# A change to a kernel

A Trainium2 kernel in raw Bass. Each change is traced through the code before it is run; then its result is given, and at the end why.

## The inputs

From the reference program:

~~~python
kernel_name = 'mk_conv_preact_d2_conv_nchw64_2e1203'
~~~

The reference program's inputs, by name, type and shape:

~~~text
x: float32 [8, 64, 256, 256]
L0_conv_weights1: float32 [64, 64, 32, 32]
L0_conv_weights2: float32 [64, 64, 32, 32]
L1_conv_Wq: float32 [64, 64]
L1_conv_bq: float32 [64]
L1_conv_Wk: float32 [64, 64]
L1_conv_bk: float32 [64]
L1_conv_Wv: float32 [64, 64]
L1_conv_bv: float32 [64]
L1_conv_Wo: float32 [8, 64]
L1_conv_bo: float32 [8]
~~~

## The kernel

This version passes the check below. Parts that the changes do not touch are left out, as marked.

~~~python
from contextlib import ExitStack
import concourse.bass as bass
import numpy as np
from concourse import mybir
F32 = mybir.dt.float32
I32 = mybir.dt.int32
U32 = mybir.dt.uint32
ALU = mybir.AluOpType
ACT = mybir.ActivationFunctionType
AX = mybir.AxisListType
P = 128
B, C, H, W = 8, 64, 256, 256
MODES = 32
KH = 2 * MODES
R = 4
GP = 512
J = GP // P
GROUPS = H * W // GP
GROUP_BITS = GROUPS.bit_length() - 1
NG = J * R
SEG = GROUPS // 4
TURN = 8
RX = 8
RR = 4
RP = 4
EPS = 1e-5
KV = 2 * C
QO = C + 2 * R
LAST = TURN - 1
HELPED = NG - 2
EARLY = J - 1
SPREAD = TURN - 1
PIECES = 4
C_DR = 0
C_DC = C_DR + 2 * KH
C_DH = C_DC + 2 * MODES
C_DW = C_DH + 2 * P
C_ID = C_DW + W
C_GX = C_ID + P
C_GY = C_GX + NG
C_GM = C_GY + GROUPS + TURN
C_END = C_GM + P
# ... lines 43 to 61 left out
    px = J * p[:, None] + np.arange(J)[None, :]
# ... lines 63 to 69 left out
def batches(eng, body):
    body(0, 0)
    with eng.Fori(0, (B - 2) // 2) as i:
        body(2 * i + 1, 1)
        body(2 * i + 2, 0)
    body(B - 1, 1)
def slots(eng, body, first=False, last=False, count=SEG):
    turns = count // TURN
    lo, hi = (1 if first else 0), (turns - 1 if last else turns)
    if first:
        for u in range(TURN):
            body(u, u)
    with eng.Fori(lo, hi) as t:
        for u in range(TURN):
            body(TURN * t + u, u)
    if last:
        for u in range(TURN):
            body(TURN * (turns - 1) + u, u)
def uses(s, u, ring):
    return (s - u) // TURN * (TURN // ring) + u // ring + 1
def buffer_of(u):
    return RR if u == LAST else u % RR
# ... lines 92 to 100 left out
def reached(s, lag):
    return not isinstance(s, int) or s >= lag
def value(eng, v):
    return v if isinstance(v, int) else eng.to_reg(v)
def at_least(eng, sem, value):
    if isinstance(value, int) and value <= 0:
        return
    eng.wait_ge(sem, value)
def spectral_conv_and_sampled_attention(nc, x, w1, w2, Wq, bq, Wk, bk, Wv, bv, Wo, bo, consts, out):
    ctx = ExitStack()
    with ctx:
        def sb(name, shape, dt=F32):
            return ctx.enter_context(nc.sbuf_tensor(name, shape, dt))
        def sem(name):
            return ctx.enter_context(nc.semaphore(name))
        def sems(name, n):
            return [sem(f"{name}{i}") for i in range(n)]
        x1 = nc.dram_tensor("x1", (B * GROUPS, C, GP), F32, kind="Internal").ap()
        tab = [nc.dram_tensor(f"kv_rows{i}", (H * W, KV), F32, kind="Internal").ap() for i in range(2)]
        x_planes = x.rearrange("b c (p j) w -> (b c) p (j w)", j=2)
        out_v = out.rearrange("b c (s g) w -> b c s (g w)", s=GROUPS)
        w_modes = [w.rearrange("i o x y -> i o (x y)") for w in (w1, w2)]
        tab_v = [t.rearrange("(g p j) c -> g p (j c)", p=P, j=J) for t in tab]
# ... lines 124 to 128 left out
        ident = cst[:, C_ID:C_GX]
# ... lines 130 to 133 left out
        wb = sb("wb", [C + 1, 3, C + 1])
        wob = sb("wob", [2 * R, C + 1])
        woT = sb("woT", [C + 1, 2 * R])
        waug = sb("waug", [C + 1, KV + QO])
        norm = sb("norm", [C + 1, C + 1])
        wkv = sb("wkv", [C + 1, KV])
        wqo = sb("wqo", [C + 1, 2, QO])
        xg = sb("xg", [C + 1, RX, GP])
        qs = sb("qs", [P, RR, J * C])
        idx = sb("idx", [P, RR, NG], U32)
        pos = sb("pos", [P, 2, NG])
        posi = sb("posi", [P, 2, NG], I32)
        posr = sb("posr", [P, 2, NG])
        above = sb("above", [P, 2, NG])
        rows = sb("rows", [P, RR + 1, NG, KV])
        xe = sb("xe", [C + 1, GP])
        pose = sb("pose", [P, 2, 2])
        posei = sb("posei", [P, 2, 2], I32)
        poser = sb("poser", [P, 2, 2])
        abovee = sb("abovee", [P, 2, 2])
        idxe = sb("idxe", [P, 2])
        idxt = sb("idxt", [2, P], I32)
        prod = sb("prod", [P, NG, C])
        pv = prod
        ysum = sb("ysum", [P, J, C])
        score = sb("score", [P, NG])
        xa = sb("xa", [P, RP, 2, GP])
        T1 = sb("T1", [P, 2, KH, C])
# ... lines 162 to 166 left out
        x1o = sb("x1o", [P, 2, 2, GP])
        xd = sb("xd", [C + 1, 2, 4, GP])
        V = xd[0:MODES, :, :, :].rearrange("m a g f -> m (a g f)").rearrange("m (o h k) -> m o h k", o=C, h=2)
        kvs = sb("kvs", [P, 2, 4, J * KV])
        Us = kvs[:, 0, 0:2, 0:W]
        bn = sb("bn", [P, C, 6])
        bnv = bn[:, :, :].rearrange("p c (e k) -> p c e k", e=2)
        msq = sb("msq", [P, C, 2])
# ... lines 175 to 184 left out
        def bank(name):
            return ctx.enter_context(nc.psum_tensor(name, [P, 512], F32))
        ps_qo = [bank("ps_qo0"), bank("ps_qo1")]
        ps_y = bank("ps_y")
        ps_m = bank("ps_m")
        off_early = ps_qo[0][:, J * QO:J * QO + 2 * R]
        idx_early = ps_qo[1][0:2, J * QO:J * QO + P]
        ps_a = bank("ps_a")
        ps_b = [bank(f"ps_b{i}") for i in range(3)]
        PM_SUM, PM_GS, PM_MB, PM_W = 0, 4, 64, 128
        q = ps_a[:, 0:J * C]
        attn = ps_a[:, J * C:J * C + NG]
        consts_loaded = sem("consts_loaded")
        weights_loaded = sem("weights_loaded")
        memsets_done = sem("memsets_done")
# ... lines 200 to 203 left out
        q_copied = sem("q_copied")
# ... lines 205 to 214 left out
        score_ready = sem("score_ready")
        attn_ready = sem("attn_ready")
        q_staged = sem("q_staged")
        pv_done = sem("pv_done")
        y_summed = sem("y_summed")
        y_ready = sem("y_ready")
        out_ready = sem("out_ready")
# ... lines 222 to 240 left out
        x1_written = sem("x1_written")
        x1_stored = sems("x1_stored", 2)
        xd_loaded = sems("xd_loaded", 2)
        kv_ready = sem("kv_ready")
        kv_copied = sem("kv_copied")
        kv_stored = sems("kv_stored", 2)
        mean_raw = sem("mean_raw")
        stat_step = sem("stat_step")
        sums_ready = sem("sums_ready")
# ... lines 250 to 252 left out
        wn_ready = sem("wn_ready")
        wkvqo_ready = sem("wkvqo_ready")
        STAT_STEPS = 11
        def lead(eng):
            eng.wait_ge(consts_loaded, 16)
        def table_complete(eng, b):
            stored = value(eng, 16 * (SEG // 2) * (b + 1))
            lead(eng)
            for k in range(2):
                eng.wait_ge(kv_stored[k], stored)
        def take_rows(eng, engine, which, landed, G, u, par, piece=0, pieces=1):
            if u == 0:
                return
# ... lines 266 to 273 left out
                skip_runtime_bounds_check_because="the positions are clamped to the image")
            for k, pixel in enumerate(picked):
                p = a + k
                eng.dma_start(rows[p:p + 1, RR, HELPED + which, :], tab[par][bass.ds(pixel, 1), :]).then_inc(landed, 16)
        block = ctx.enter_context(nc.Block())
        @block.sync
        def _(sp):
# ... lines 281 to 294 left out
            def load_mixing(n, s, u):
                if u % 2 == 0:
                    at_least(sp, mixed, SEG * n + s - 2)
                    for half in range(2):
                        sp.dma_start(wm[C * half:C * (half + 1), u // 2 % 2, :, :],
                                     w_modes[half][:, :, bass.ds(MODES * s, 2 * MODES)]).then_inc(wm_loaded[u // 2 % 2], 16)
            def load_groups(n, s, u):
                at_least(sp, kv_ready, GROUPS * n + 4 * s - 4)
                sp.dma_start(xd[0:C, u % 2, :, :], x1[bass.ds(GROUPS * n + 4 * s, 4), :, :].rearrange("g c f -> c g f")
                             ).then_inc(xd_loaded[u % 2], 16)
            def x1_complete(n):
                for k in range(2):
# ... lines 307 to 365 left out
                def slot_d(s, u):
                    store_and_load(G0 + 3 * SEG + s, u)
                    if isinstance(s, int) and s == 0:
                        x1_complete(n)
                    load_groups(n, s, u)
                    help_gather(G0 + 3 * SEG + s, u)
# ... lines 372 to 381 left out
        def _(pool):
            def gather(G, u, par):
                ready, used = value(pool, G + 1), value(pool, G - RR + 1)
                lead(pool)
                pool.wait_ge(idx_ready, ready)
                at_least(pool, pv_done, used)
                v = buffer_of(u)
                for k in range(HELPED if u == LAST else NG):
                    nc.gpsimd.indirect_dma_start(
                        out=rows[:, v, k, :], out_offset=None, in_=tab[par],
                        in_offset=bass.IndirectOffsetOnAxis(ap=idx[:, u % RR, k:k + 1], axis=0),
                    ).then_inc(gathered[v][k * 2 // NG], 16)
            def batch(b, par):
                table_complete(pool, b)
                slots(pool, lambda s, u: gather(GROUPS * b + s, u, par),
                      first=isinstance(b, int) and b == 0, count=GROUPS)
            batches(pool, batch)
        @block.tensor
        def _(pe):
            mm_ = nc.tensor.matmul
            pe.wait_ge(consts_loaded, 16)
            def rowdct(n, s, u):
                k = SEG * n + s
                at_least(pe, t1_written, k - 1)
                at_least(pe, kv_copied, GROUPS * n)
                pe.wait_ge(xa_loaded[u % RP], 16 * (2 * SEG // RP * n + uses(s, u, RP)))
                T = ps_b[u % 2][:, 0:4 * KH].rearrange("w (v i k) -> w v i k", v=2, i=2)
                for v in range(2):
                    for i in range(2):
                        for j in range(2):
                            a = j * W + v * P
                            last = mm_(T[:, v, i, :], xa[:, u % RP, i, a:a + P], Dr[:, j, :], start=(j == 0), stop=(j == 1))
                last.then_inc(rowdct_done, 1)
# ... lines 415 to 466 left out
            def stage_c(n, s, u):
                if not is_end(s):
                    columns(n, s, u)
                if reached(s, 1):
                    planes(n, s - 1, (u - 1) % TURN)
            def kv(n, s, u):
                pe.wait_ge(xd_loaded[u % 2], 16 * (SEG // 2 * n + uses(s, u, 2)))
                for i in range(4):
                    at_least(pe, kv_copied, GROUPS * n + 4 * s + i - 1)
                    px = xd[:, u % 2, i, :].rearrange("c (p j) -> c j p", j=J)
                    for j in range(J):
                        last = mm_(ps_b[i % 2][:, KV * j:KV * (j + 1)], px[:, j, :], wkv[:, :], start=True, stop=True)
                    last.then_inc(kv_ready, 1)
            def statistic(f):
                pe.wait_ge(stat_step, STAT_STEPS * f + 5)
                for q in range(2):
                    last = mm_(ps_m[0:C, PM_SUM + q:PM_SUM + q + 1], st[:, C * q:C * (q + 1)], ones[:, 0:1],
                               start=True, stop=True)
                last.then_inc(sums_ready, 1)
                pe.wait_ge(stat_step, STAT_STEPS * f + 6)
                mm_(ps_m[:, PM_GS:PM_GS + 2], gmean, cs[:, :], start=True, stop=True).then_inc(sums_ready, 1)
            def spread_mean(n):
                pe.wait_ge(mean_spread, 2 * n + 1)
                mm_(ps_m[:, PM_MB:PM_MB + C], ones[0:C, :], meanc, start=True, stop=True).then_inc(mean_spread, 1)
            def normalised_weights(n):
                pe.wait_ge(norm_ready, 2 * (n + 1))
                mm_(ps_m[0:C + 1, PM_W:PM_W + KV + QO], norm[:, :], waug[:, :], start=True, stop=True).then_inc(wn_ready, 1)
            def front(G, u, par):
                at_least(pe, q_copied, G - 1)
                pe.wait_ge(xg_loaded[u], 16 * uses(G, u, RX))
                px = xg[:, u, :].rearrange("c (p j) -> c j p", j=J)
                for j in range(J):
                    last = mm_(ps_qo[u % 2][:, QO * j:QO * (j + 1)], px[:, j, :], wqo[:, par, :], start=True, stop=True)
                if u == 0:
                    loaded = value(pe, 2 * G + 16)
                    lead(pe)
                    pe.wait_ge(xe_loaded, loaded)
                    last = mm_(off_early, xe[:, :].rearrange("c (p j) -> c j p", j=J)[:, EARLY, :], wqo[:, par, C:QO],
                               start=True, stop=True)
                if u == 1:
                    ready = value(pe, (G - 1) // TURN + 1)
                    lead(pe)
                    pe.wait_ge(idxe_ready, ready)
                    last = nc.tensor.transpose(idx_early, idxe[:, :], ident)
                last.then_inc(qo_ready, 1)
            def finish(G, u):
                summed, written = value(pe, G + 1), value(pe, G)
                lead(pe)
                pe.wait_ge(y_summed, summed)
                at_least(pe, out_ready, written)
                for j in range(J):
                    last = nc.tensor.transpose(ps_y[0:C, P * j:P * (j + 1)], ysum[:, j, :], ident)
                last.then_inc(y_ready, 1)
            slots(pe, lambda s, u: rowdct(0, s, u), first=True)
            pe.wait_ge(weights_loaded, 16 * 8)
            pe.wait_ge(memsets_done, 11)
            for i in range(3):
                nc.tensor.transpose(ps_m[0:C + 1, C * i:C * (i + 1)], wb[0:C, i, :], ident[0:C, 0:C])
            nc.tensor.transpose(ps_m[0:C + 1, 3 * C:3 * C + 2 * R], wob[:, :], ident[0:2 * R, 0:2 * R]
# ... lines 526 to 534 left out
            stage_c(0, SEG, 0)
            statistic(1)
            normalised_weights(0)
            pe.wait_ge(wkvqo_ready, 2)
            front(0, 0, 0)
            slots(pe, lambda s, u: kv(0, s, u), first=True)
            def batch(b, par):
                n = b + 1
                G0 = GROUPS * b
                first = isinstance(b, int) and b == 0
                def main(G, u, wpar=par, has_next=True):
                    if has_next:
                        front(G + 1, (u + 1) % TURN, wpar)
                    if not isinstance(G, int) or G >= 2:
                        finish(G - 2, (u - 2) % TURN)
                if isinstance(b, int) and b == B - 1:
                    slots(pe, lambda s, u: main(G0 + s, u, has_next=not (isinstance(s, int) and s == GROUPS - 1)),
                          last=True, count=GROUPS)
                    return
                def slot_a(s, u):
                    main(G0 + s, u)
                    rowdct(n, s, u)
                def slot_b(s, u):
                    main(G0 + SEG + s, u)
                    stage_b(n, s, u)
                def slot_c(s, u):
                    main(G0 + 2 * SEG + s, u)
                    stage_c(n, s, u)
                def slot_d(s, u):
                    main(G0 + 3 * SEG + s, u, 1 - par if isinstance(s, int) and s == SEG - 1 else par)
                    kv(n, s, u)
                slots(pe, slot_a, first=first)
                statistic(2 * n)
                spread_mean(n)
                slots(pe, slot_b, first=True)
                stage_b(n, SEG, 0)
                slots(pe, slot_c, first=True)
                stage_c(n, SEG, 0)
                statistic(2 * n + 1)
                normalised_weights(n)
                ready = value(pe, 2 * (n + 1))
                lead(pe)
                pe.wait_ge(wkvqo_ready, ready)
                slots(pe, slot_d, last=True)
            batches(pe, batch)
            finish(B * GROUPS - 2, TURN - 2)
            finish(B * GROUPS - 1, TURN - 1)
        @block.vector
        def _(dve):
            v_ = nc.vector
            v_.memset(ones[:, :], 1.0).then_inc(memsets_done, 1)
            v_.memset(xg[C:C + 1, :, :], 1.0).then_inc(memsets_done, 1)
            v_.memset(xd[C:C + 1, :, :, :], 1.0).then_inc(memsets_done, 1)
            v_.memset(xe[C:C + 1, :], 1.0).then_inc(memsets_done, 1)
            v_.memset(norm[C:C + 1, 0:C], 0.0).then_inc(memsets_done, 1)
            v_.memset(norm[C:C + 1, C:C + 1], 1.0).then_inc(memsets_done, 1)
            v_.memset(wb[C:C + 1, :, 0:C], 0.0).then_inc(memsets_done, 1)
            v_.memset(wb[C:C + 1, :, C:C + 1], 1.0).then_inc(memsets_done, 1)
            v_.memset(idx[:, :, :], 0).then_inc(memsets_done, 1)
            v_.memset(xds[:, :, :, :], 0.0).then_inc(memsets_done, 1)
            v_.memset(Vs[:, :, :], 0.0).then_inc(memsets_done, 1)
            dve.wait_ge(memsets_done, 11)
            dve.wait_ge(consts_loaded, 16)
            def plane_statistics(n, s, phase, planes):
                for i in range(2):
# ... lines 600 to 626 left out
            def stage_c(n, s, u):
                if reached(s, 1):
                    add_planes(n, s - 1, (u - 1) % TURN)
            def keep_kv(n, s, u):
                at_least(dve, kv_stored[u % 2], 16 * (SEG // 2 * n + uses(s, u, 2) - 1))
                for i in range(4):
                    dve.wait_ge(kv_ready, GROUPS * n + 4 * s + i + 1)
                    v_.tensor_copy(kvs[:, u % 2, i, :], ps_b[i % 2][:, :]).then_inc(kv_copied, 1)
            def statistic(n, phase):
                f = STAT_STEPS * (2 * n + phase)
                dve.wait_ge(bn_done, 2 * SEG * (2 * n + phase + 1))
# ... lines 638 to 669 left out
            def normalisation(n):
                v_.tensor_scalar(norm[0:C, 0:C], ident[0:C, 0:C], rstd[0:C, 0:1], None, op0=ALU.mult)\
                    .then_inc(norm_ready, 1)
                v_.scalar_tensor_tensor(out=norm[0:C, C:C + 1], in0=gs[0:C, 0:1], scalar=-1.0, in1=rstd[0:C, :],
                                        op0=ALU.mult, op1=ALU.mult).then_inc(norm_ready, 1)
            def front(G, s, u):
                off = ps_qo[u % 2][:, 0:QO * J].rearrange("p (j q) -> p j q", j=J)[:, :, C:QO]\
                    .rearrange("p j (r a) -> p j r a", a=2)
                px = pos[:, 0, :].rearrange("p (j r) -> p j r", j=J)
                py = pos[:, 1, :].rearrange("p (j r) -> p j r", j=J)
# ... lines 680 to 719 left out
            def attend(G, u):
                v = buffer_of(u)
                for k in range(2):
                    columns = (HELPED if u == LAST else NG) - NG // 2 if k else NG // 2
                    dve.wait_ge(gathered[v][k], 16 * columns * buffer_uses(G, u))
                if u == LAST:
                    dve.wait_ge(rows_from_sp, 16 * P * ((G - LAST) // TURN + 1))
                    dve.wait_ge(rows_from_act, 16 * P * ((G - LAST) // TURN + 1))
                dve.wait_ge(q_staged, G + 1)
                q_px = q.rearrange("p (j c) -> p j c", j=J).unsqueeze(2).broadcast_to([P, J, R, C])
                v_.tensor_tensor(prod[:, :, :].rearrange("p (j r) c -> p j r c", j=J),
                                 rows[:, v, :, 0:C].rearrange("p (j r) c -> p j r c", j=J), q_px, op=ALU.mult)\
                    .then_inc(prod_done, 1)
                dve.wait_ge(prod_done, G + 1)
                v_.tensor_reduce(score[:, :], prod[:, :, :], axis=AX.X, op=ALU.add).then_inc(score_ready, 1)
                dve.wait_ge(attn_ready, G + 1)
                v_.tensor_tensor(pv[:, :, :], rows[:, v, :, C:KV],
                                 attn.unsqueeze(2).broadcast_to([P, NG, C]), op=ALU.mult).then_inc(pv_done, 1)
                dve.wait_ge(pv_done, G + 1)
                v_.tensor_reduce(ysum[:, :, :], pv[:, :, :].rearrange("p (j r) c -> p j c r", j=J), axis=AX.X, op=ALU.add)\
                    .then_inc(y_summed, 1)
            def finish(G, u):
                dve.wait_ge(y_ready, G + 1)
                x1_px = xg[0:C, u, :].rearrange("c (p j) -> c j p", j=J)
                v_.tensor_tensor(x1_px, ps_y[0:C, :].rearrange("c (j p) -> c j p", j=J), x1_px, op=ALU.add)\
                    .then_inc(out_ready, 1)
# ... lines 746 to 751 left out
            statistic(0, 1)
            normalisation(0)
            front(0, 0, 0)
            slots(dve, lambda s, u: keep_kv(0, s, u), first=True)
            def batch(b, par):
                n = b + 1
                G0 = GROUPS * b
                first = isinstance(b, int) and b == 0
                def main(s, u, prepare=None, has_next=True):
                    G = G0 + s
                    if has_next:
                        front(G + 1, s + 1, (u + 1) % TURN)
                    if prepare:
                        prepare()
                    if not isinstance(G, int) or G >= 2:
                        finish(G - 2, (u - 2) % TURN)
                    if not isinstance(G, int) or G >= 1:
                        attend(G - 1, (u - 1) % TURN)
                if isinstance(b, int) and b == B - 1:
# ... lines 771 to 773 left out
                def slot_a(s, u):
                    main(s, u, lambda: rowdct_statistics(n, s, u))
                def slot_b(s, u):
                    main(SEG + s, u, lambda: scale_spectrum(n, s, u))
                def slot_c(s, u):
                    main(2 * SEG + s, u, lambda: stage_c(n, s, u))
# ... lines 780 to 784 left out
                stage_c(n, SEG, 0)
                statistic(n, 1)
                normalisation(n)
                slots(dve, lambda s, u: main(3 * SEG + s, u, lambda: keep_kv(n, s, u)))
            batches(dve, batch)
            finish(B * GROUPS - 2, TURN - 2)
            attend(B * GROUPS - 1, TURN - 1)
            finish(B * GROUPS - 1, TURN - 1)
        @block.scalar
        def _(act):
            def copy(o, i):
                return nc.scalar.activation(o, i, ACT.Copy)
# ... lines 797 to 833 left out
                    keep_modes(n, SEG - 1)
            def stage_channels(n, s, u):
                k = SEG * n + s
                act.wait_ge(memsets_done, 11)
                at_least(act, u_ready, k)
                for i in range(2):
                    last = copy(Vs[MODES * i:MODES * (i + 1), i, :],
# ... lines 841 to 852 left out
            def stage_c(n, s, u, rows_piece=None):
                if not is_end(s):
                    stage_channels(n, s, u)
                if rows_piece:
                    rows_piece(0)
                if reached(s, 2):
                    store_x1(n, s - 2, (u - 2) % TURN)
                if rows_piece:
                    rows_piece(1)
                    rows_piece(2)
                if not is_end(s):
                    keep_columns(n, s, u)
                else:
                    store_x1(n, SEG - 1, TURN - 1)
            def before_c(n):
                act.wait_ge(v_written, SEG * (n + 1))
                for k in range(2):
                    at_least(act, kv_stored[k], 16 * (SEG // 2) * n)
            def keep_kv(n, s, u, par, rows_piece=None):
                if rows_piece:
                    for i in range(PIECES - 1):
                        rows_piece(i)
                act.wait_ge(kv_copied, GROUPS * n + 4 * s + 4)
                act.dma_start(tab_v[par][bass.ds(4 * s, 4), :, :].rearrange("g p f -> p g f"), kvs[:, u % 2, :, :])\
                    .then_inc(kv_stored[u % 2], 16)
            def deviation(n, phase):
                act.wait_ge(stat_step, STAT_STEPS * (2 * n + phase) + 10)
                nc.scalar.activation(std[:, :], vare[:, :], ACT.Sqrt).then_inc(std_ready, 1)
            def keep_weights(n, par):
                act.wait_ge(wn_ready, n + 1)
                copy(wkv[:, :], ps_m[0:C + 1, PM_W:PM_W + KV]).then_inc(wkvqo_ready, 1)
                copy(wqo[:, par, :], ps_m[0:C + 1, PM_W + KV:PM_W + KV + QO]).then_inc(wkvqo_ready, 1)
            def front(G, u):
                act.wait_ge(qo_ready, G + 1)
                act.wait_ge(pos_step, 7 * G + 2)
                if u == 0:
                    act.wait_ge(early_step, 7 * (G // TURN) + 2)
                if u == 1:
                    at_least(act, rows_from_sp, 16 * P * ((G - 1) // TURN))
                    at_least(act, rows_from_act, 16 * P * ((G - 1) // TURN))
                    copy(idxt[:, :], idx_early).then_inc(idxt_ready, 1)
                at_least(act, q_staged, G - RR + 1)
                copy(qs[:, u % RR, :].rearrange("p (j c) -> p j c", j=J),
                     ps_qo[u % 2][:, 0:QO * J].rearrange("p (j q) -> p j q", j=J)[:, :, 0:C]).then_inc(q_copied, 1)
            def attend(G, u, rows_piece=None):
                act.wait_ge(q_copied, G + 1)
                at_least(act, pv_done, G)
                copy(q, qs[:, u % RR, :]).then_inc(q_staged, 1)
                if rows_piece:
                    rows_piece(PIECES - 1)
                act.wait_ge(score_ready, G + 1)
                nc.scalar.activation(attn, score[:, :], ACT.Sigmoid, scale=float(C) ** -0.5)\
                    .then_inc(attn_ready, 1)
# ... lines 906 to 918 left out
            deviation(0, 1)
            keep_weights(0, 0)
            front(0, 0)
            slots(act, lambda s, u: keep_kv(0, s, u, 0), first=True)
            def batch(b, par):
                n = b + 1
                G0 = GROUPS * b
                first = isinstance(b, int) and b == 0
                def main(G, u, prepare=None, has_next=True):
                    def rows_piece(i):
                        take_rows(act, mybir.EngineType.Activation, 1, rows_from_act, G, u, par, i, PIECES)
                    if has_next:
                        front(G + 1, (u + 1) % TURN)
                    if prepare:
                        prepare(rows_piece)
                    else:
                        for i in range(PIECES - 1):
                            rows_piece(i)
                    if not isinstance(G, int) or G >= 1:
                        attend(G - 1, (u - 1) % TURN, rows_piece)
                table_complete(act, b)
                if isinstance(b, int) and b == B - 1:
# ... lines 941 to 943 left out
                def slot_a(s, u):
                    main(G0 + s, u, lambda rows_piece: keep_rowdct(n, s, u, rows_piece))
                def slot_b(s, u):
                    main(G0 + SEG + s, u, lambda rows_piece: stage_b(n, s, u, rows_piece))
                def slot_c(s, u):
                    main(G0 + 2 * SEG + s, u, lambda rows_piece: stage_c(n, s, u, rows_piece))
                def slot_d(s, u):
                    main(G0 + 3 * SEG + s, u, lambda rows_piece: keep_kv(n, s, u, 1 - par, rows_piece))
                slots(act, slot_a, first=first)
                deviation(n, 0)
                act.wait_ge(t1_adjusted, 2 * (n + 1))
# ... lines 955 to 961 left out
                slots(act, slot_d)
            batches(act, batch)
            attend(B * GROUPS - 1, TURN - 1)
_INS = ["x", "L0_conv_weights1", "L0_conv_weights2", "L1_conv_Wq", "L1_conv_bq", "L1_conv_Wk", "L1_conv_bk",
        "L1_conv_Wv", "L1_conv_bv", "L1_conv_Wo", "L1_conv_bo"]
def kernel(**inputs):
    import numpy as _np
# ... lines 969 to 974 left out
    for name, a in named:
        arrays[f"in_{name}"] = a
        args.append(nc.dram_tensor(f"in_{name}", a.shape, _mybir.dt.from_np(a.dtype), kind="ExternalInput").ap())
    args.append(nc.dram_tensor("out_x", (B, C, H, W), _mybir.dt.float32, kind="ExternalOutput").ap())
# ... lines 979 to 982 left out
~~~

## The check

Each version is built for the chip and then run in the instruction-level simulator with its race detector on. The run must end, and the outputs must be finite and agree with the reference within bounds. A version can fail by a data race, a semaphore race, a deadlock, NaN or inf, wrong values, a read of memory that it has not written, or a refusal by the build. The simulator fills memory that was never written with NaN and refuses most reads of bytes that still belong to an earlier tile.

## Change 1, to the kernel above

~~~diff
--- before.py
+++ after.py
@@ -24,8 +24,8 @@
 RR = 4
 RP = 4
 EPS = 1e-5
-KV = 2 * C
-QO = C + 2 * R
+CA = C + 1
+QO = CA + 2 * R
 LAST = TURN - 1
 HELPED = NG - 2
 EARLY = J - 1
@@ -116,7 +116,7 @@
         def sems(name, n):
             return [sem(f"{name}{i}") for i in range(n)]
         x1 = nc.dram_tensor("x1", (B * GROUPS, C, GP), F32, kind="Internal").ap()
-        tab = [nc.dram_tensor(f"kv_rows{i}", (H * W, KV), F32, kind="Internal").ap() for i in range(2)]
+        tab = [nc.dram_tensor(f"x1_rows{i}", (H * W, C), F32, kind="Internal").ap() for i in range(2)]
         x_planes = x.rearrange("b c (p j) w -> (b c) p (j w)", j=2)
         out_v = out.rearrange("b c (s g) w -> b c s (g w)", s=GROUPS)
         w_modes = [w.rearrange("i o x y -> i o (x y)") for w in (w1, w2)]
@@ -134,18 +134,20 @@
         wb = sb("wb", [C + 1, 3, C + 1])
         wob = sb("wob", [2 * R, C + 1])
         woT = sb("woT", [C + 1, 2 * R])
-        waug = sb("waug", [C + 1, KV + QO])
+        waug = sb("waug", [CA, 3 * C + 2 * R])
         norm = sb("norm", [C + 1, C + 1])
-        wkv = sb("wkv", [C + 1, KV])
+        wv = sb("wv", [CA, 2, C])
+        qkT = sb("qkT", [C, 2 * CA])
+        yT = sb("yT", [CA, GP])
         wqo = sb("wqo", [C + 1, 2, QO])
         xg = sb("xg", [C + 1, RX, GP])
-        qs = sb("qs", [P, RR, J * C])
+        qs = sb("qs", [P, RR, J * CA])
         idx = sb("idx", [P, RR, NG], U32)
         pos = sb("pos", [P, 2, NG])
         posi = sb("posi", [P, 2, NG], I32)
         posr = sb("posr", [P, 2, NG])
         above = sb("above", [P, 2, NG])
-        rows = sb("rows", [P, RR + 1, NG, KV])
+        rows = sb("rows", [P, RR + 1, NG, CA])
         xe = sb("xe", [C + 1, GP])
         pose = sb("pose", [P, 2, 2])
         posei = sb("posei", [P, 2, 2], I32)
@@ -153,9 +155,9 @@
         abovee = sb("abovee", [P, 2, 2])
         idxe = sb("idxe", [P, 2])
         idxt = sb("idxt", [2, P], I32)
-        prod = sb("prod", [P, NG, C])
+        prod = sb("prod", [P, NG, CA])
         pv = prod
-        ysum = sb("ysum", [P, J, C])
+        ysum = sb("ysum", [P, J, CA])
         score = sb("score", [P, NG])
         xa = sb("xa", [P, RP, 2, GP])
         T1 = sb("T1", [P, 2, KH, C])
@@ -167,8 +169,8 @@
         x1o = sb("x1o", [P, 2, 2, GP])
         xd = sb("xd", [C + 1, 2, 4, GP])
         V = xd[0:MODES, :, :, :].rearrange("m a g f -> m (a g f)").rearrange("m (o h k) -> m o h k", o=C, h=2)
-        kvs = sb("kvs", [P, 2, 4, J * KV])
-        Us = kvs[:, 0, 0:2, 0:W]
+        xrows = sb("xrows", [P, 2, 4, J * C])
+        Us = xrows[:, 0, 0:2, 0:W]
         bn = sb("bn", [P, C, 6])
         bnv = bn[:, :, :].rearrange("p c (e k) -> p c e k", e=2)
         msq = sb("msq", [P, C, 2])
@@ -192,8 +194,10 @@
         ps_a = bank("ps_a")
         ps_b = [bank(f"ps_b{i}") for i in range(3)]
         PM_SUM, PM_GS, PM_MB, PM_W = 0, 4, 64, 128
-        q = ps_a[:, 0:J * C]
-        attn = ps_a[:, J * C:J * C + NG]
+        PM_QT = PM_W + 2 * C + 2 * R
+        PM_QK = PM_QT + 2 * CA
+        q = ps_a[:, 0:J * CA]
+        attn = ps_a[:, J * CA:J * CA + NG]
         consts_loaded = sem("consts_loaded")
         weights_loaded = sem("weights_loaded")
         memsets_done = sem("memsets_done")
@@ -215,6 +219,10 @@
         score_ready = sem("score_ready")
         attn_ready = sem("attn_ready")
         q_staged = sem("q_staged")
+        y_turned = sem("y_turned")
+        y_kept = sem("y_kept")
+        qk_ready = sem("qk_ready")
+        qk_done = sem("qk_done")
         pv_done = sem("pv_done")
         y_summed = sem("y_summed")
         y_ready = sem("y_ready")
@@ -241,9 +249,9 @@
         x1_written = sem("x1_written")
         x1_stored = sems("x1_stored", 2)
         xd_loaded = sems("xd_loaded", 2)
-        kv_ready = sem("kv_ready")
-        kv_copied = sem("kv_copied")
-        kv_stored = sems("kv_stored", 2)
+        rows_ready = sem("rows_ready")
+        rows_copied = sem("rows_copied")
+        rows_stored = sems("rows_stored", 2)
         mean_raw = sem("mean_raw")
         stat_step = sem("stat_step")
         sums_ready = sem("sums_ready")
@@ -259,7 +267,7 @@
             stored = value(eng, 16 * (SEG // 2) * (b + 1))
             lead(eng)
             for k in range(2):
-                eng.wait_ge(kv_stored[k], stored)
+                eng.wait_ge(rows_stored[k], stored)
         def take_rows(eng, engine, which, landed, G, u, par, piece=0, pieces=1):
             if u == 0:
                 return
@@ -274,7 +282,7 @@
                 skip_runtime_bounds_check_because="the positions are clamped to the image")
             for k, pixel in enumerate(picked):
                 p = a + k
-                eng.dma_start(rows[p:p + 1, RR, HELPED + which, :], tab[par][bass.ds(pixel, 1), :]).then_inc(landed, 16)
+                eng.dma_start(rows[p:p + 1, RR, HELPED + which, 0:C], tab[par][bass.ds(pixel, 1), :]).then_inc(landed, 16)
         block = ctx.enter_context(nc.Block())
         @block.sync
         def _(sp):
@@ -299,7 +307,7 @@
                         sp.dma_start(wm[C * half:C * (half + 1), u // 2 % 2, :, :],
                                      w_modes[half][:, :, bass.ds(MODES * s, 2 * MODES)]).then_inc(wm_loaded[u // 2 % 2], 16)
             def load_groups(n, s, u):
-                at_least(sp, kv_ready, GROUPS * n + 4 * s - 4)
+                at_least(sp, rows_ready, 2 * (SEG * n + s) - 2)
                 sp.dma_start(xd[0:C, u % 2, :, :], x1[bass.ds(GROUPS * n + 4 * s, 4), :, :].rearrange("g c f -> c g f")
                              ).then_inc(xd_loaded[u % 2], 16)
             def x1_complete(n):
@@ -388,7 +396,7 @@
                 v = buffer_of(u)
                 for k in range(HELPED if u == LAST else NG):
                     nc.gpsimd.indirect_dma_start(
-                        out=rows[:, v, k, :], out_offset=None, in_=tab[par],
+                        out=rows[:, v, k, 0:C], out_offset=None, in_=tab[par],
                         in_offset=bass.IndirectOffsetOnAxis(ap=idx[:, u % RR, k:k + 1], axis=0),
                     ).then_inc(gathered[v][k * 2 // NG], 16)
             def batch(b, par):
@@ -403,7 +411,7 @@
             def rowdct(n, s, u):
                 k = SEG * n + s
                 at_least(pe, t1_written, k - 1)
-                at_least(pe, kv_copied, GROUPS * n)
+                at_least(pe, rows_copied, 2 * SEG * n)
                 pe.wait_ge(xa_loaded[u % RP], 16 * (2 * SEG // RP * n + uses(s, u, RP)))
                 T = ps_b[u % 2][:, 0:4 * KH].rearrange("w (v i k) -> w v i k", v=2, i=2)
                 for v in range(2):
@@ -469,14 +477,20 @@
                     columns(n, s, u)
                 if reached(s, 1):
                     planes(n, s - 1, (u - 1) % TURN)
-            def kv(n, s, u):
-                pe.wait_ge(xd_loaded[u % 2], 16 * (SEG // 2 * n + uses(s, u, 2)))
-                for i in range(4):
-                    at_least(pe, kv_copied, GROUPS * n + 4 * s + i - 1)
-                    px = xd[:, u % 2, i, :].rearrange("c (p j) -> c j p", j=J)
-                    for j in range(J):
-                        last = mm_(ps_b[i % 2][:, KV * j:KV * (j + 1)], px[:, j, :], wkv[:, :], start=True, stop=True)
-                    last.then_inc(kv_ready, 1)
+            def turn_rows(n, s, u):
+                loaded = value(pe, 16 * (SEG // 2 * n + uses(s, u, 2)))
+                lead(pe)
+                pe.wait_ge(xd_loaded[u % 2], loaded)
+                for half in range(2):
+                    copied = value(pe, 2 * (SEG * n + s) + half - 1)
+                    lead(pe)
+                    at_least(pe, rows_copied, copied)
+                    for i in range(2):
+                        px = xd[0:C, u % 2, 2 * half + i, :].rearrange("c (p j) -> c j p", j=J)
+                        for j in range(J):
+                            at = C * (J * i + j)
+                            last = nc.tensor.transpose(ps_b[half][:, at:at + C], px[:, j, :], ident[0:C, 0:C])
+                    last.then_inc(rows_ready, 1)
             def statistic(f):
                 pe.wait_ge(stat_step, STAT_STEPS * f + 5)
                 for q in range(2):
@@ -490,7 +504,14 @@
                 mm_(ps_m[:, PM_MB:PM_MB + C], ones[0:C, :], meanc, start=True, stop=True).then_inc(mean_spread, 1)
             def normalised_weights(n):
                 pe.wait_ge(norm_ready, 2 * (n + 1))
-                mm_(ps_m[0:C + 1, PM_W:PM_W + KV + QO], norm[:, :], waug[:, :], start=True, stop=True).then_inc(wn_ready, 1)
+                mm_(ps_m[0:CA, PM_W:PM_QT], norm[:, :], waug[:, C:3 * C + 2 * R], start=True, stop=True)
+                mm_(ps_m[0:C, PM_QT:PM_QT + CA], waug[:, 2 * C:3 * C], norm[:, :], start=True, stop=True)
+                mm_(ps_m[0:C, PM_QT + CA:PM_QK], waug[:, 0:C], norm[:, :], start=True, stop=True).then_inc(wn_ready, 1)
+                ready = value(pe, n + 1)
+                lead(pe)
+                pe.wait_ge(qk_ready, ready)
+                mm_(ps_m[0:CA, PM_QK:PM_QK + CA], qkT[:, 0:CA], qkT[:, CA:2 * CA], start=True, stop=True)\
+                    .then_inc(qk_done, 1)
             def front(G, u, par):
                 at_least(pe, q_copied, G - 1)
                 pe.wait_ge(xg_loaded[u], 16 * uses(G, u, RX))
@@ -501,7 +522,7 @@
                     loaded = value(pe, 2 * G + 16)
                     lead(pe)
                     pe.wait_ge(xe_loaded, loaded)
-                    last = mm_(off_early, xe[:, :].rearrange("c (p j) -> c j p", j=J)[:, EARLY, :], wqo[:, par, C:QO],
+                    last = mm_(off_early, xe[:, :].rearrange("c (p j) -> c j p", j=J)[:, EARLY, :], wqo[:, par, CA:QO],
                                start=True, stop=True)
                 if u == 1:
                     ready = value(pe, (G - 1) // TURN + 1)
@@ -509,17 +530,22 @@
                     pe.wait_ge(idxe_ready, ready)
                     last = nc.tensor.transpose(idx_early, idxe[:, :], ident)
                 last.then_inc(qo_ready, 1)
-            def finish(G, u):
+            def turn_sums(G):
                 summed, written = value(pe, G + 1), value(pe, G)
                 lead(pe)
                 pe.wait_ge(y_summed, summed)
                 at_least(pe, out_ready, written)
                 for j in range(J):
-                    last = nc.tensor.transpose(ps_y[0:C, P * j:P * (j + 1)], ysum[:, j, :], ident)
-                last.then_inc(y_ready, 1)
+                    last = nc.tensor.transpose(ps_y[0:CA, P * j:P * (j + 1)], ysum[:, j, :], ident)
+                last.then_inc(y_turned, 1)
+            def project(G, wpar):
+                kept = value(pe, G + 1)
+                lead(pe)
+                pe.wait_ge(y_kept, kept)
+                mm_(ps_y[0:C, :], wv[:, wpar, :], yT[:, :], start=True, stop=True).then_inc(y_ready, 1)
             slots(pe, lambda s, u: rowdct(0, s, u), first=True)
             pe.wait_ge(weights_loaded, 16 * 8)
-            pe.wait_ge(memsets_done, 11)
+            pe.wait_ge(memsets_done, 12)
             for i in range(3):
                 nc.tensor.transpose(ps_m[0:C + 1, C * i:C * (i + 1)], wb[0:C, i, :], ident[0:C, 0:C])
             nc.tensor.transpose(ps_m[0:C + 1, 3 * C:3 * C + 2 * R], wob[:, :], ident[0:2 * R, 0:2 * R]
@@ -535,24 +561,27 @@
             stage_c(0, SEG, 0)
             statistic(1)
             normalised_weights(0)
-            pe.wait_ge(wkvqo_ready, 2)
+            pe.wait_ge(wkvqo_ready, 3)
             front(0, 0, 0)
-            slots(pe, lambda s, u: kv(0, s, u), first=True)
+            slots(pe, lambda s, u: turn_rows(0, s, u), first=True)
             def batch(b, par):
                 n = b + 1
                 G0 = GROUPS * b
                 first = isinstance(b, int) and b == 0
-                def main(G, u, wpar=par, has_next=True):
+                def main(G, u, wpar=par, has_next=True, vpar=par):
                     if has_next:
                         front(G + 1, (u + 1) % TURN, wpar)
+                    if not isinstance(G, int) or G >= 3:
+                        project(G - 3, vpar)
                     if not isinstance(G, int) or G >= 2:
-                        finish(G - 2, (u - 2) % TURN)
+                        turn_sums(G - 2)
                 if isinstance(b, int) and b == B - 1:
-                    slots(pe, lambda s, u: main(G0 + s, u, has_next=not (isinstance(s, int) and s == GROUPS - 1)),
-                          last=True, count=GROUPS)
+                    slots(pe, lambda s, u: main(G0 + s, u, has_next=not (isinstance(s, int) and s == GROUPS - 1),
+                                                vpar=1 - par if isinstance(s, int) and s < 3 else par),
+                          first=True, last=True, count=GROUPS)
                     return
                 def slot_a(s, u):
-                    main(G0 + s, u)
+                    main(G0 + s, u, vpar=1 - par if isinstance(s, int) and s < 3 else par)
                     rowdct(n, s, u)
                 def slot_b(s, u):
                     main(G0 + SEG + s, u)
@@ -562,8 +591,8 @@
                     stage_c(n, s, u)
                 def slot_d(s, u):
                     main(G0 + 3 * SEG + s, u, 1 - par if isinstance(s, int) and s == SEG - 1 else par)
-                    kv(n, s, u)
-                slots(pe, slot_a, first=first)
+                    turn_rows(n, s, u)
+                slots(pe, slot_a, first=True)
                 statistic(2 * n)
                 spread_mean(n)
                 slots(pe, slot_b, first=True)
@@ -572,13 +601,16 @@
                 stage_c(n, SEG, 0)
                 statistic(2 * n + 1)
                 normalised_weights(n)
-                ready = value(pe, 2 * (n + 1))
+                ready = value(pe, 3 * (n + 1))
                 lead(pe)
                 pe.wait_ge(wkvqo_ready, ready)
                 slots(pe, slot_d, last=True)
             batches(pe, batch)
-            finish(B * GROUPS - 2, TURN - 2)
-            finish(B * GROUPS - 1, TURN - 1)
+            project(B * GROUPS - 3, (B - 1) % 2)
+            turn_sums(B * GROUPS - 2)
+            project(B * GROUPS - 2, (B - 1) % 2)
+            turn_sums(B * GROUPS - 1)
+            project(B * GROUPS - 1, (B - 1) % 2)
         @block.vector
         def _(dve):
             v_ = nc.vector
@@ -586,6 +618,7 @@
             v_.memset(xg[C:C + 1, :, :], 1.0).then_inc(memsets_done, 1)
             v_.memset(xd[C:C + 1, :, :, :], 1.0).then_inc(memsets_done, 1)
             v_.memset(xe[C:C + 1, :], 1.0).then_inc(memsets_done, 1)
+            v_.memset(rows[:, :, :, C:CA], 1.0).then_inc(memsets_done, 1)
             v_.memset(norm[C:C + 1, 0:C], 0.0).then_inc(memsets_done, 1)
             v_.memset(norm[C:C + 1, C:C + 1], 1.0).then_inc(memsets_done, 1)
             v_.memset(wb[C:C + 1, :, 0:C], 0.0).then_inc(memsets_done, 1)
@@ -593,7 +626,7 @@
             v_.memset(idx[:, :, :], 0).then_inc(memsets_done, 1)
             v_.memset(xds[:, :, :, :], 0.0).then_inc(memsets_done, 1)
             v_.memset(Vs[:, :, :], 0.0).then_inc(memsets_done, 1)
-            dve.wait_ge(memsets_done, 11)
+            dve.wait_ge(memsets_done, 12)
             dve.wait_ge(consts_loaded, 16)
             def plane_statistics(n, s, phase, planes):
                 for i in range(2):
@@ -627,11 +660,12 @@
             def stage_c(n, s, u):
                 if reached(s, 1):
                     add_planes(n, s - 1, (u - 1) % TURN)
-            def keep_kv(n, s, u):
-                at_least(dve, kv_stored[u % 2], 16 * (SEG // 2 * n + uses(s, u, 2) - 1))
-                for i in range(4):
-                    dve.wait_ge(kv_ready, GROUPS * n + 4 * s + i + 1)
-                    v_.tensor_copy(kvs[:, u % 2, i, :], ps_b[i % 2][:, :]).then_inc(kv_copied, 1)
+            def keep_rows(n, s, u):
+                at_least(dve, rows_stored[u % 2], 16 * (SEG // 2 * n + uses(s, u, 2) - 1))
+                for half in range(2):
+                    dve.wait_ge(rows_ready, 2 * (SEG * n + s) + half + 1)
+                    v_.tensor_copy(xrows[:, u % 2, 2 * half:2 * half + 2, :].rearrange("p g f -> p (g f)"), ps_b[half][:, :])\
+                        .then_inc(rows_copied, 1)
             def statistic(n, phase):
                 f = STAT_STEPS * (2 * n + phase)
                 dve.wait_ge(bn_done, 2 * SEG * (2 * n + phase + 1))
@@ -673,7 +707,7 @@
                 v_.scalar_tensor_tensor(out=norm[0:C, C:C + 1], in0=gs[0:C, 0:1], scalar=-1.0, in1=rstd[0:C, :],
                                         op0=ALU.mult, op1=ALU.mult).then_inc(norm_ready, 1)
             def front(G, s, u):
-                off = ps_qo[u % 2][:, 0:QO * J].rearrange("p (j q) -> p j q", j=J)[:, :, C:QO]\
+                off = ps_qo[u % 2][:, 0:QO * J].rearrange("p (j q) -> p j q", j=J)[:, :, CA:QO]\
                     .rearrange("p j (r a) -> p j r a", a=2)
                 px = pos[:, 0, :].rearrange("p (j r) -> p j r", j=J)
                 py = pos[:, 1, :].rearrange("p (j r) -> p j r", j=J)
@@ -726,15 +760,17 @@
                     dve.wait_ge(rows_from_sp, 16 * P * ((G - LAST) // TURN + 1))
                     dve.wait_ge(rows_from_act, 16 * P * ((G - LAST) // TURN + 1))
                 dve.wait_ge(q_staged, G + 1)
-                q_px = q.rearrange("p (j c) -> p j c", j=J).unsqueeze(2).broadcast_to([P, J, R, C])
+                at_least(dve, y_summed, G)
+                q_px = q.rearrange("p (j c) -> p j c", j=J).unsqueeze(2).broadcast_to([P, J, R, CA])
                 v_.tensor_tensor(prod[:, :, :].rearrange("p (j r) c -> p j r c", j=J),
-                                 rows[:, v, :, 0:C].rearrange("p (j r) c -> p j r c", j=J), q_px, op=ALU.mult)\
+                                 rows[:, v, :, :].rearrange("p (j r) c -> p j r c", j=J), q_px, op=ALU.mult)\
                     .then_inc(prod_done, 1)
                 dve.wait_ge(prod_done, G + 1)
                 v_.tensor_reduce(score[:, :], prod[:, :, :], axis=AX.X, op=ALU.add).then_inc(score_ready, 1)
                 dve.wait_ge(attn_ready, G + 1)
-                v_.tensor_tensor(pv[:, :, :], rows[:, v, :, C:KV],
-                                 attn.unsqueeze(2).broadcast_to([P, NG, C]), op=ALU.mult).then_inc(pv_done, 1)
+                v_.tensor_tensor(pv[:, :, :], rows[:, v, :, :],
+                                 attn.unsqueeze(2).broadcast_to([P, NG, CA]), op=ALU.mult).then_inc(pv_done, 1)
+                at_least(dve, y_turned, G)
                 dve.wait_ge(pv_done, G + 1)
                 v_.tensor_reduce(ysum[:, :, :], pv[:, :, :].rearrange("p (j r) c -> p j c r", j=J), axis=AX.X, op=ALU.add)\
                     .then_inc(y_summed, 1)
@@ -752,7 +788,7 @@
             statistic(0, 1)
             normalisation(0)
             front(0, 0, 0)
-            slots(dve, lambda s, u: keep_kv(0, s, u), first=True)
+            slots(dve, lambda s, u: keep_rows(0, s, u), first=True)
             def batch(b, par):
                 n = b + 1
                 G0 = GROUPS * b
@@ -761,10 +797,10 @@
                     G = G0 + s
                     if has_next:
                         front(G + 1, s + 1, (u + 1) % TURN)
+                    if not isinstance(G, int) or G >= 3:
+                        finish(G - 3, (u - 3) % TURN)
                     if prepare:
                         prepare()
-                    if not isinstance(G, int) or G >= 2:
-                        finish(G - 2, (u - 2) % TURN)
                     if not isinstance(G, int) or G >= 1:
                         attend(G - 1, (u - 1) % TURN)
                 if isinstance(b, int) and b == B - 1:
@@ -785,10 +821,11 @@
                 stage_c(n, SEG, 0)
                 statistic(n, 1)
                 normalisation(n)
-                slots(dve, lambda s, u: main(3 * SEG + s, u, lambda: keep_kv(n, s, u)))
+                slots(dve, lambda s, u: main(3 * SEG + s, u, lambda: keep_rows(n, s, u)))
             batches(dve, batch)
+            finish(B * GROUPS - 3, TURN - 3)
+            attend(B * GROUPS - 1, TURN - 1)
             finish(B * GROUPS - 2, TURN - 2)
-            attend(B * GROUPS - 1, TURN - 1)
             finish(B * GROUPS - 1, TURN - 1)
         @block.scalar
         def _(act):
@@ -834,7 +871,7 @@
                     keep_modes(n, SEG - 1)
             def stage_channels(n, s, u):
                 k = SEG * n + s
-                act.wait_ge(memsets_done, 11)
+                act.wait_ge(memsets_done, 12)
                 at_least(act, u_ready, k)
                 for i in range(2):
                     last = copy(Vs[MODES * i:MODES * (i + 1), i, :],
@@ -867,21 +904,24 @@
             def before_c(n):
                 act.wait_ge(v_written, SEG * (n + 1))
                 for k in range(2):
-                    at_least(act, kv_stored[k], 16 * (SEG // 2) * n)
-            def keep_kv(n, s, u, par, rows_piece=None):
+                    at_least(act, rows_stored[k], 16 * (SEG // 2) * n)
+            def keep_rows(n, s, u, par, rows_piece=None):
                 if rows_piece:
                     for i in range(PIECES - 1):
                         rows_piece(i)
-                act.wait_ge(kv_copied, GROUPS * n + 4 * s + 4)
-                act.dma_start(tab_v[par][bass.ds(4 * s, 4), :, :].rearrange("g p f -> p g f"), kvs[:, u % 2, :, :])\
-                    .then_inc(kv_stored[u % 2], 16)
+                act.wait_ge(rows_copied, 2 * (SEG * n + s) + 2)
+                act.dma_start(tab_v[par][bass.ds(4 * s, 4), :, :].rearrange("g p f -> p g f"), xrows[:, u % 2, :, :])\
+                    .then_inc(rows_stored[u % 2], 16)
             def deviation(n, phase):
                 act.wait_ge(stat_step, STAT_STEPS * (2 * n + phase) + 10)
                 nc.scalar.activation(std[:, :], vare[:, :], ACT.Sqrt).then_inc(std_ready, 1)
             def keep_weights(n, par):
                 act.wait_ge(wn_ready, n + 1)
-                copy(wkv[:, :], ps_m[0:C + 1, PM_W:PM_W + KV]).then_inc(wkvqo_ready, 1)
-                copy(wqo[:, par, :], ps_m[0:C + 1, PM_W + KV:PM_W + KV + QO]).then_inc(wkvqo_ready, 1)
+                copy(wv[:, par, :], ps_m[0:CA, PM_W:PM_W + C]).then_inc(wkvqo_ready, 1)
+                copy(wqo[:, par, CA:QO], ps_m[0:CA, PM_W + 2 * C:PM_QT]).then_inc(wkvqo_ready, 1)
+                copy(qkT[:, :], ps_m[0:C, PM_QT:PM_QK]).then_inc(qk_ready, 1)
+                act.wait_ge(qk_done, n + 1)
+                copy(wqo[:, par, 0:CA], ps_m[0:CA, PM_QK:PM_QK + CA]).then_inc(wkvqo_ready, 1)
             def front(G, u):
                 act.wait_ge(qo_ready, G + 1)
                 act.wait_ge(pos_step, 7 * G + 2)
@@ -893,7 +933,11 @@
                     copy(idxt[:, :], idx_early).then_inc(idxt_ready, 1)
                 at_least(act, q_staged, G - RR + 1)
                 copy(qs[:, u % RR, :].rearrange("p (j c) -> p j c", j=J),
-                     ps_qo[u % 2][:, 0:QO * J].rearrange("p (j q) -> p j q", j=J)[:, :, 0:C]).then_inc(q_copied, 1)
+                     ps_qo[u % 2][:, 0:QO * J].rearrange("p (j q) -> p j q", j=J)[:, :, 0:CA]).then_inc(q_copied, 1)
+            def keep_sums(G):
+                act.wait_ge(y_turned, G + 1)
+                at_least(act, y_ready, G)
+                copy(yT[:, :], ps_y[0:CA, :]).then_inc(y_kept, 1)
             def attend(G, u, rows_piece=None):
                 act.wait_ge(q_copied, G + 1)
                 at_least(act, pv_done, G)
@@ -919,7 +963,7 @@
             deviation(0, 1)
             keep_weights(0, 0)
             front(0, 0)
-            slots(act, lambda s, u: keep_kv(0, s, u, 0), first=True)
+            slots(act, lambda s, u: keep_rows(0, s, u, 0), first=True)
             def batch(b, par):
                 n = b + 1
                 G0 = GROUPS * b
@@ -934,6 +978,8 @@
                     else:
                         for i in range(PIECES - 1):
                             rows_piece(i)
+                    if not isinstance(G, int) or G >= 2:
+                        keep_sums(G - 2)
                     if not isinstance(G, int) or G >= 1:
                         attend(G - 1, (u - 1) % TURN, rows_piece)
                 table_complete(act, b)
@@ -948,7 +994,7 @@
                 def slot_c(s, u):
                     main(G0 + 2 * SEG + s, u, lambda rows_piece: stage_c(n, s, u, rows_piece))
                 def slot_d(s, u):
-                    main(G0 + 3 * SEG + s, u, lambda rows_piece: keep_kv(n, s, u, 1 - par, rows_piece))
+                    main(G0 + 3 * SEG + s, u, lambda rows_piece: keep_rows(n, s, u, 1 - par, rows_piece))
                 slots(act, slot_a, first=first)
                 deviation(n, 0)
                 act.wait_ge(t1_adjusted, 2 * (n + 1))
@@ -962,6 +1008,8 @@
                 slots(act, slot_d)
             batches(act, batch)
             attend(B * GROUPS - 1, TURN - 1)
+            keep_sums(B * GROUPS - 2)
+            keep_sums(B * GROUPS - 1)
 _INS = ["x", "L0_conv_weights1", "L0_conv_weights2", "L1_conv_Wq", "L1_conv_bq", "L1_conv_Wk", "L1_conv_bk",
         "L1_conv_Wv", "L1_conv_bv", "L1_conv_Wo", "L1_conv_bo"]
 def kernel(**inputs):
~~~

### Trace

1. The hunks in order.
- Constants: KV is dropped, CA = 65, QO = 65 + 8 = 73.
- `tab` becomes [H*W, 64].
- SBUF: `waug` [65, 200], new `wv`, `qkT`, `yT`; `qs`, `rows`, `prod`, `ysum` are CA wide; `xrows` replaces `kvs`.
- PSUM: `PM_QT`, `PM_QK`; `q` and `attn` move in `ps_a`.
- Semaphores: `y_turned`, `y_kept`, `qk_ready`, `qk_done`; the kv_* ones are renamed rows_*.
- `take_rows` and `gather` write columns 0:C. `load_groups` and `rowdct` have new counts.
- PE: `turn_rows`, `normalised_weights`, `front`, `turn_sums`, `project`, peeled slots, new tail.
- DVE: one more memset, `keep_rows`, `front`, `attend`, `finish` at G-3, tail.
- ACT: `keep_rows`, `keep_weights`, `front`, `keep_sums`, tail.

2. Do the PSUM ranges fit 512 words? J*QO = 292, `off_early` 292:300, `idx_early` 292:420. `q` 0:260, `attn` 260:276. PM_QT = 128+128+8 = 264, PM_QK = 394, end 459. `turn_rows` has at ≤ 64*7 = 448, end 512. All fit. SBUF: `rows` falls from 40960 to 20800 bytes per partition and `kvs` from 16384 to 8192, so the total shrinks.

3. Weights algebra. The old single product put wkv at 0:128 and q, offsets after it, so `waug` is K 0:64, V 64:128, Q 128:192, offsets 192:200. The new first product takes `waug[:, C:3*C+2*R]`, 136 columns: V at 128:192, Q at 192:256, offsets at 256:264. `wv` copies 128:192, and `wqo[CA:QO]` copies 256:264. The second and third are waugQ^T·norm and waugK^T·norm, each [64, 65], the transposes of the normalised weights. Then qkT[:,0:65]^T @ qkT[:,65:130] = Wq'·Wk'^T, [65, 65]. Its product with [x;1] gives a vector whose dot with the gathered [x;1] is the old score. V is linear in [x;1], so summing attn*[x;1] and projecting by `wv` matches, bias included through the ones column.

4. Who writes the ones column? `v_.memset(rows[:, :, :, C:CA], 1.0)` covers all five buffers; gathers and single-row DMAs write 0:C only. The memsets number ones, xg, xd, xe, rows, norm twice, wb twice, idx, xds, Vs: 12. The printed waits are 12 on PE, DVE and ACT. DVE passes its own wait before attending.

5. Handshake in `keep_weights`. PE increments `wn_ready` on the third matmul; matmuls complete in program order, per the Trainium skill's TensorE page. ACT copies wv, offsets, qkT and increments `qk_ready`; PE waits n+1, writes 394:459, increments `qk_done`; ACT waits n+1. ACT is strict FIFO, so its three reads of bank ps_m precede that write. `wkvqo_ready` gets 1+1+1 = 3, and PE waits 3 and 3*(n+1). No cycle.

6. `turn_rows`. With k = SEG*n+s, half 0 waits `rows_copied` ≥ 2k-1 and half 1 waits ≥ 2k. After slot k-1 half 0 the count is 2k-1; after half 1 it is 2k. So each bank is copied before overwrite. k=0: -1 and 0, skipped; k=5: 9 and 10; k=31: 61 and 62. DVE waits 2k+1, 2k+2; ACT stores after 2k+2. `load_groups` waits `rows_ready` ≥ 2k-2, exactly the end of slot k-2, the last `turn_rows` slot to read that xd half. `rowdct` waits 2*SEG*n, all copies. The transpose is [64,128] by identity 64 to [128,64], and the copy keeps (group, j, c), which matches `tab_v`. `Us` needs W = 256 = J*C; it fits. `rows_stored` still gains 16 per slot, 16 stores per parity per batch.

7. Can `ps_y` collide or be overwritten? Transposes(G) wait `y_summed` G+1 and `out_ready` G. ACT reads after `y_turned` G+1 and increments `y_kept`; PE projects after G+1; DVE reads after `y_ready` G+1, then increments `out_ready`. Four ordered phases per group on one bank. `yT` is rewritten only after `y_ready` ≥ G, meaning project(G-1) is done. The transpose output covers 65 partitions, all read and initialised.

8. `ysum`, `prod`, `ps_a`. The product write waits `y_summed` ≥ G, so the former reduction has read `prod`. The `ysum` write waits `y_turned` ≥ G, so transposes(G-1) are done. ACT writes `q` after `pv_done` ≥ G and `attn` after `score_ready`, when DVE has left the bank. Each DVE product has one PSUM input, which the Trainium skill's PSUM page permits.

9. Deadlock at trip G? PE does front(G+1), project(G-3), turn_sums(G-2). project(G-3) needs keep_sums(G-3), ACT trip G-1. turn_sums(G-2) needs attend(G-2), DVE trip G-1, and finish(G-3), DVE trip G before `prepare`. ACT keep_sums(G-2) then feeds attend(G-1), and DVE attend(G-1) waits `y_turned` ≥ G-1, supplied. ACT's `prepare` comes before keep_sums, but it needs PE's stage of trip G, which rests on trip G-1 only. First trips: G=2 turns 0, G=3 projects 0; all three engines use the same limits.

10. Tail, N = 1024. PE: project(1021), turn 1022, project 1022, turn 1023, project 1023. DVE: finish 1021, attend 1023, finish 1022, finish 1023. ACT: attend 1023, keep 1022, keep 1023. turn(1022) needs out 1022, from finish 1021; attend 1023 needs `y_turned` 1023, from it; then keep, project, finish, turn(1023), keep, project, finish. It ends.

11. Parity. In trips s = 0..2 project works on G0+s-3, the previous batch, and `vpar=1-par` covers these since `first=True` makes s an int. At s=3 it is `par`. The last batch is peeled too, and the tail uses (B-1)%2 = 1. `wv[1-par]` is rewritten after segment C, ordered through `wn_ready` behind PE's earlier projections.

12. `finish` is a trip later; does SP's `store_and_load` stall? Its lines are left out. It sits before `load_groups(s)` in slot_d. In the old code finish(G-2) followed `prepare`, which needs that load, so a wait for finish(G-2) there would already have hung. It may wait at most for finish(G-3), and that now runs in trip G before `prepare`. No new cycle follows. The xg slot rewritten is (u-3)%8, its own group's.

13. Weighing. No printed line yields a fault. The riskiest new access is the three-engine reuse of `ps_y`, closed by `at_least(pe, out_ready, written)` and `pe.wait_ge(y_kept, kept)`. Remaining doubt lies in left-out lines of SP and the early path. The forecast is that the version will pass.

Verdict before the run: it passes the check (chance of passing: 85 in 100).

### Result

The version passed the check. It also gave the right result on a Trainium2 chip.

## Why change 1 passed

A near version failed with a data race:

~~~text
RaceCondition: Single-core race (core 0)
WRITE(ysum) without proper synchronization with prior op READ(ysum) which is PE instruction #26708, but this WRITE is only synchronized with PE instructions through #26707.
Prior Instruction I-37713 :  PE Matmult wait:S[out_ready]>=1022 out=[dt.float32@ps_y_set:[[512, 65], [1, 128]]] in=[dt.float32@cst_set+704:[[1112, 128], [1, 128]], dt.float32@ysum_set:[[260, 128], [1, 65]]] start_tensor_calc=True stop_tensor_calc=True is_transpose=True tile_size=(128, 128) tile_position=(0, 0) 
[cut]
~~~

From that version to this one:

~~~diff
--- before.py
+++ after.py
@@ -771,4 +771,5 @@
                 v_.tensor_tensor(pv[:, :, :], rows[:, v, :, :],
                                  attn.unsqueeze(2).broadcast_to([P, NG, CA]), op=ALU.mult).then_inc(pv_done, 1)
+                at_least(dve, y_turned, G)
                 dve.wait_ge(pv_done, G + 1)
                 v_.tensor_reduce(ysum[:, :, :], pv[:, :, :].rearrange("p (j r) c -> p j c r", j=J), axis=AX.X, op=ALU.add)\
~~~

The easiest place to break was the single buffer `ysum`: PE transposes it in `turn_sums`, and DVE rewrites it in the next group's `attend`. The line that keeps it right is `at_least(dve, y_turned, G)`, the only line the near version lacks.

In a steady trip that order exists anyway. ACT runs `keep_sums(G - 2)`, which waits `y_turned` ≥ G-1, before `attend(G - 1, ...)` increments `q_staged`, and DVE waits for `q_staged`. The tail drops this cover: ACT runs `attend(B * GROUPS - 1, TURN - 1)` before `keep_sums(B * GROUPS - 2)`. DVE has then only waited, in `finish(B * GROUPS - 3, TURN - 3)`, for the projection of group 1021. PE issues that just before the transposes of 1022.

The message fits. The prior read is a transpose of `ysum` with `wait:S[out_ready]>=1022`, so it is `turn_sums(1022)`, and DVE is synchronized only through #26707, likely that projection. The unnamed write is likely the reduction of `attend(1023)`. There the added wait asks for `y_turned` ≥ 1023, which the last transpose of 1022 supplies.

The rule comes from the code and the message: a rewrite by another engine needs a wait that covers the reader's completion. The version with the line passed in the simulator and gave the right result on a chip.

The trace in hindsight. Step 8 decided it: "The `ysum` write waits `y_turned` ≥ G, so transposes(G-1) are done." Step 10 has the tail order, but neither notes that only there `q_staged` gives no cover.

Step 9 is false in "which rests on trip G-1 only". PE's stage of trip G follows `turn_sums(G - 2)`, which waits `out_ready` ≥ G-2 from `finish(G - 3)` in DVE trip G. No cycle follows: that finish precedes `prepare`, and its projection needs `keep_sums(G-3)` from ACT trip G-1.

Step 12 inferred the limit on left-out `store_and_load` from its place before `load_groups` in `slot_d`; its own waits are not printed. Its xg slot claim is true: `finish(G - 3, (u - 3) % TURN)` writes `xg[0:C, u, :]` with the turn of its own group. The pass settles that no hang or race arose there. Step 13 ranked `ps_y` riskiest; the near run failed at `ysum`.

To carry over. When a change adds a producer-consumer stage to a software pipeline, check each single-buffered rewrite in the peeled tail separately: an order that another engine's wait supplies in the steady loop can vanish where the tail calls that engine's steps in another order.
